# A change to a kernel

A Trainium2 kernel in raw Bass. Each change is traced through the code before it is run; then its result is given, and at the end why.

## The inputs

From the reference program:

~~~python
kernel_name = 'mk_decoder_postln_d4_seqx_r8_c3b6ec'
~~~

The reference program's inputs, by name, type and shape:

~~~text
x: float32 [8, 128, 256]
ctx_1024: float32 [8, 128, 128]
fside_BxSx2_0: float32 [8, 128, 2]
mask_BxS2_bf1: bool [8, 128]
L0_attn_Win: float32 [12320, 256]
L0_attn_Wout: float32 [256, 2048]
L0_attn_A_log: float32 [32]
L0_attn_dt_bias: float32 [32]
L0_attn_conv_w_x: float32 [32, 64, 4]
L0_attn_conv_w_b: float32 [32, 128, 4]
L0_attn_conv_w_c: float32 [32, 128, 4]
L0_xattn_Wq: float32 [256, 256]
L0_xattn_Wkv: float32 [128, 512]
L0_xattn_Wout: float32 [256, 256]
L0_xattn_bout: float32 [256]
L0_ffn_Wr: float32 [256, 8]
L0_ffn_br: float32 [8]
L0_ffn_Wd: float32 [8, 256, 16]
L0_ffn_bd: float32 [8, 16]
L0_ffn_Wu: float32 [8, 16, 256]
L0_ffn_bu: float32 [8, 256]
L1_attn_W_x: float32 [96, 256]
L1_attn_W_dt: float32 [256, 64]
L1_attn_b_dt: float32 [256]
L1_attn_A_log: float32 [256, 16]
L1_attn_D: float32 [256]
L1_xattn_Wq: float32 [256, 256]
L1_xattn_bq: float32 [256]
L1_xattn_Wk: float32 [128, 256]
L1_xattn_bk: float32 [256]
L1_xattn_Wv: float32 [128, 256]
L1_xattn_bv: float32 [256]
L1_xattn_Wkv_dca: float32 [128, 512]
L1_xattn_bkv_dca: float32 [512]
L1_xattn_qn_w: float32 [16]
L1_xattn_qn_b: float32 [16]
L1_xattn_kn_w: float32 [16]
L1_xattn_kn_b: float32 [16]
L1_xattn_kn_dca_w: float32 [16]
L1_xattn_kn_dca_b: float32 [16]
L1_xattn_Wo: float32 [256, 256]
L1_xattn_bo: float32 [256]
L1_ffn_w1: float32 [704, 256]
L1_ffn_w2: float32 [256, 704]
L1_ffn_w3: float32 [704, 256]
L2_attn_Wq: float32 [256, 256]
L2_attn_bq: float32 [256]
L2_attn_Wk: float32 [256, 256]
L2_attn_bk: float32 [256]
L2_attn_Wv: float32 [256, 256]
L2_attn_bv: float32 [256]
L2_attn_Wo: float32 [256, 256]
L2_attn_bo: float32 [256]
L2_xattn_Wq: float32 [256, 2048]
L2_xattn_Wk: float32 [128, 1024]
L2_xattn_Wv: float32 [128, 1024]
L2_xattn_Wo: float32 [2048, 256]
L2_ffn_weight: float32 [256, 256]
L2_ffn_scale: float32 [256]
L2_ffn_expert_masks: float32 [32, 256, 256]
L2_ffn_router_w: float32 [32, 256]
L3_attn_Wq: float32 [256, 256]
L3_attn_Wk: float32 [256, 256]
L3_attn_Wv: float32 [256, 256]
L3_attn_Wo: float32 [256, 256]
L3_xattn_Wq: float32 [256, 256]
L3_xattn_Wkv: float32 [128, 512]
L3_xattn_Wout: float32 [256, 256]
L3_xattn_bout: float32 [256]
L3_ffn_w_gate: float32 [704, 256]
L3_ffn_w_up: float32 [704, 256]
L3_ffn_w_down: float32 [256, 704]
L3_ffn_up_reorder_index: int32 [256]
L3_ffn_down_reorder_index: int32 [704]
~~~

## The kernel

This version passes the check below. Parts that the changes do not touch are left out, as marked.

~~~python
from collections import namedtuple
from contextlib import ExitStack
import numpy as np
import concourse.bass as bass
from concourse import mybir
F32 = mybir.dt.float32
F32R = mybir.dt.float32r
BF16 = mybir.dt.bfloat16
F16 = mybir.dt.float16
I32 = mybir.dt.int32
U16 = mybir.dt.uint16
ALU = mybir.AluOpType
ACT = mybir.ActivationFunctionType
AX = mybir.AxisListType
P = 128
B = 8
D = 256
DC = D // P
T = B * P
SSM_H = 32
DCA = 16
RANK, NS = 64, 16
HID = 704
# ... lines 24 to 28 left out
        self.sem = ctx.enter_context(nc.semaphore(name))
        self.base = 0
        self.here = 0
    def up(self, trips=1):
        self.here += trips
        return self.sem
    def at(self, n):
        return n + (self.base + CREDIT + 1)
    def close(self):
        self.base += self.here
        self.here = 0
class Chain:
    def __init__(self, nc, ctx, name):
        self.sem = ctx.enter_context(nc.semaphore(name))
        self.n = 0
        self.loop = None
    def then(self, eng, ins):
        self.n += 1
        ins.then_inc(self.sem, 1)
        eng.wait_ge(self.sem, self.n if self.loop is None else self.loop + self.n)
    def enter(self, i, per_trip):
        self.before, self.per_trip = self.n, per_trip
# ... lines 51 to 88 left out
SUBLAYERS = ["L0_attn", "L0_xattn", "L0_ffn", "L1_attn", "L1_xattn", "L1_ffn",
# ... lines 90 to 121 left out
        E, _, R = i[pre + "Wd"].shape
# ... lines 123 to 143 left out
    return np.concatenate([x, b, c], axis=1).transpose(0, 2, 1, 3)
def ssm_weights(w):
    n = SSM_H // 2
    wx, wz, wb, wc, _ = np.split(w, np.cumsum([SSM_H * 64, SSM_H * 64, SSM_H * P, SSM_H * P]))
# ... lines 148 to 158 left out
def constants():
# ... lines 160 to 164 left out
    angle = np.zeros((P, P), f)
    for q in range(2):
        angle[q] = np.where(c // 4 == q, freq[(c // 2) % 2], 0) * np.where(c % 2 == 0, -1, 1)
# ... lines 168 to 182 left out
def layout(parts):
    at, out = 0, {}
    for name, a in parts:
        out[name] = (at, a.shape[1])
        at += a.shape[1]
    return out, at
def joined(parts):
    return np.ascontiguousarray(np.concatenate([a if a.shape[0] == P else padded(a) for _, a in parts], axis=1))
ARENA = (4608, 10240)
# ... lines 192 to 198 stand in the diff
    "state_ready", "read_ready", "added", "mask_loaded0", "mask_loaded1", "mask_loaded2", "mask_loaded3",
    "expert_ready", "product_ready", "product_taken", "weights0", "weights1", "split_ready", "raw_ready", "tap_ready",
    "conv_ready", "conv_silu", "x_turned", "dtx_ready", "z_psum", "z_ready", "pair_ready", "decay_psum",
    "decays_ready", "cb_psum", "mixed_ready", "y_part", "y_copied", "square_ready", "gated_ready", "squares_summed",
# ... lines 203 to 206 left out
class Program:
    def __init__(self, nc, dram, layouts, out, ctx):
        self.nc, self.dram, self.layouts, self.out = nc, dram, layouts, out
        sb = lambda name, shape, dt=F32: ctx.enter_context(nc.sbuf_tensor(name, shape, dt))
        self.psum = ctx.enter_context(nc.psum_tensor("psum", [P, 8 * 512], F32))
        self.bank = [self.psum[:, n * 512:(n + 1) * 512] for n in range(8)]
        self.X = sb("X", [P, B, D])
        self.XT = sb("XT", [P, DC, T])
        self.ctxT = sb("ctxT", [P, T])
        self.arena = [sb(f"arena{n}", [P, ARENA[n]]) for n in range(2)]
        self.const = sb("const", [P, layouts["const"][1]])
        self.const16 = sb("const16", [P, 10 * P], BF16)
        self.cos = sb("cos", [P, T])
        self.sin = sb("sin", [P, T])
        self.tiny = sb("tiny", [P, 8])
        self.signals = {name: Signal(nc, ctx, name) for name in SIGNALS}
        self.s = namedtuple("Signals", SIGNALS)(*(self.signals[name] for name in SIGNALS))
        self.dve_chain = Chain(nc, ctx, "dve_chain")
        self.act_chain = Chain(nc, ctx, "act_chain")
        self.pool_chain = Chain(nc, ctx, "pool_chain")
        self.sub = 0
    def c(self, name):
        at, n = self.layouts["const"][0][name]
        return self.const[:, at:at + n]
    def c16(self, name):
        at, n = CONST16[name]
        return self.const16[:, at:at + n]
    def w(self, name):
        at, n = self.layouts[SUBLAYERS[self.sub]][0][name]
# ... lines 236 to 238 left out
    def close(self):
        for s in self.signals.values():
            s.close()
    def load_next(self, sync):
        nxt = self.sub + 1
        if nxt in self.subs and self.layouts[SUBLAYERS[nxt]][1]:
            n = self.layouts[SUBLAYERS[nxt]][1]
            sync.dma_start(self.arena[nxt % 2][:, :n], self.dram[SUBLAYERS[nxt]]).then_inc(
                self.s.weights_loaded.up(16), 16)
            self.weights_total = self.s.weights_loaded.at(self.s.weights_loaded.here - 1)
def prime(p, block):
    @block.sync
    def _(sync):
        for sig in p.signals.values():
# ... lines 253 to 272 stand in the diff
                cols = slice(q * P, (q + 1) * P)
# ... lines 274 to 286 stand in the diff
                if b % 2:
                    ins.then_inc(s.xT_psum.up(), 1)
        @block.scalar
        def _(act):
            for j in range(B // 2):
                act.wait_ge(s.xT_psum.sem, s.xT_psum.at(j))
                xT_out(nc.scalar.copy, p, j, p.bank[j])
    p.close()
# ... lines 295 to 300 stand in the diff
        sb = lambda name, shape, dt=F32: ctx.enter_context(nc.sbuf_tensor(f"{name}_{p.sub}", shape, dt))
        OT = sb("OT", [P, B, DC, P]) if O is not None else None
# ... lines 303 to 307 left out
        added = sb("added", [P, B, D]) if y is not None or O is not None else None
        J = B // 2
        src = p.X if added is None else added
        @block.sync
        def _(sync):
            if p.weights_total is not None:
                sync.wait_ge(s.weights_loaded.sem, p.weights_total)
            if last:
                for j in range(J):
                    sync.wait_ge(s.x_ready.sem, s.x_ready.at(j))
                    sync.wait_ge(s.x_odd_ready.sem, s.x_odd_ready.at(j))
                    sync.dma_start(p.out[:, 2 * j:2 * j + 2, :], p.X[:, 2 * j:2 * j + 2, :]).then_inc(s.stored.up(16), 16)
                sync.wait_ge(s.stored.sem, s.stored.at(s.stored.here - 1))
        @block.tensor
        def _(pe):
            def turn_O(j):
# ... lines 324 to 326 left out
                        ins = nc.tensor.transpose(bank[4 + j][:, k * P:(k + 1) * P], O[:, b, c * P:(c + 1) * P], p.c("ident"))
                ins.then_inc(s.oT_psum.up(), 1)
            def products(j):
                if O is not None:
                    pe.wait_ge(s.oT_ready.sem, s.oT_ready.at(j))
                if y is not None:
                    ins = y(j, bank)
                else:
                    wo = p.wc("wo", DC)
                    for b in (2 * j, 2 * j + 1):
                        for c in range(DC):
# ... lines 338 to 343 stand in the diff
                        k = b % 2 * DC + c
                        ins = nc.tensor.transpose(bank[4 + j][:, k * P:(k + 1) * P], p.X[:, b, c * P:(c + 1) * P], p.c("ident"))
                ins.then_inc(s.xT_psum.up(), 1)
            if O is not None:
# ... lines 348 to 357 left out
        def _(act):
            def O_out(j):
                act.wait_ge(s.oT_psum.sem, s.oT_psum.at(j))
                nc.scalar.copy(OT[:, 2 * j:2 * j + 2, :, :].rearrange("p b c t -> p (b c t)"), bank[4 + j][:, :]
                               ).then_inc(s.oT_ready.up(), 1)
# ... lines 363 to 366 left out
            for j in range(J + 2):
                if j < J:
                    if O is not None and j + 2 < J:
                        O_out(j + 2)
                    act.wait_ge(s.moments_ready.sem, s.moments_ready.at(j))
                    nc.scalar.activation(deviation[:, 2 * j:2 * j + 2], moments[:, 2 * j:2 * j + 2, 1], ACT.Sqrt, bias=p.tiny[:, 0:1]
                                         ).then_inc(s.deviation_ready.up(), 1)
                if 1 <= j <= J:
                    b = 2 * j - 1
                    act.wait_ge(s.shift_ready.sem, s.shift_ready.at(j - 1))
# ... lines 377 to 408 left out
        def _(pool):
            if bias is not None:
                both = bias.rearrange("p (o n) -> p o n", o=1).broadcast_to([P, 2, D])
                for j in range(J):
                    nc.gpsimd.tensor_tensor(p.X[:, 2 * j:2 * j + 2, :], p.X[:, 2 * j:2 * j + 2, :], both, ALU.add
                                            ).then_inc(s.bias_added.up(), 1)
# ... lines 415 to 420 left out
        for kind, _, eng in kinds:
# ... lines 422 to 433 left out
def project(p, QT, KT, V, rope, cross, scale, biased, heads):
    nc, s, bank = p.nc, p.s, p.bank
# ... lines 436 to 444 left out
    with ExitStack() as ctx, nc.Block(no_gpsimd_drain=True) as block:
        turned = ctx.enter_context(nc.sbuf_tensor(f"turned_{p.sub}", [P, 2, 512], F32))
# ... lines 447 to 451 left out
        def _(pool):
            nc.gpsimd.memset(by_head[:, :, :, 0, hd], 1.0)
            nc.gpsimd.memset(V[:, :, heads * (hd + 1):], 0.0)
        @block.sync
        def _(sync):
            p.load_next(sync)
# ... lines 458 to 475 left out
        def _(act):
            for n, name, k in tiles.of("act"):
                act.wait_ge(s.tile_ready.sem, s.tile_ready.at(n))
                if name == "wv":
                    ins = nc.scalar.copy(values(k), of_head(bank[n % 8][:, :]))
                else:
                    dst = (QT if name == "wq" else KT)[:, k[0], k[1] * 512:(k[1] + 1) * 512]
                    ins = nc.scalar.mul(dst, bank[n % 8][:, :], scale if name == "wq" else 1.0)
                ins.then_inc(s.tile_out_act.up(), 1)
# ... lines 485 to 510 left out
def attend(p, QT, KT, V, O, heads, causal=False, parts=((0, P),), beside=None):
    nc, s, bank = p.nc, p.s, p.bank
# ... lines 513 to 522 left out
    with ExitStack() as ctx, nc.Block(no_gpsimd_drain=True) as block:
        sb = lambda name, shape, dt=F32: ctx.enter_context(nc.sbuf_tensor(f"{name}_{p.sub}", shape, dt))
# ... lines 525 to 535 left out
        half = sb("half", [P, 2, D]) if np_ == 2 else None
# ... lines 537 to 540 left out
        turned = scores[0].bitcast(BF16)[:, 0:P]
        group = lambda r: slice(32 * r, 32 * r + 32)
        @block.sync
        def _(sync):
            sync.dma_start(pick_bits[:, :], p.dram["pick"][:, (np_ - 1) * 4 * P:np_ * 4 * P]).then_inc(s.loaded.up(16), 16)
# ... lines 546 to 562 left out
        def _(pe):
# ... lines 564 to 580 left out
                    ins = nc.tensor.matmul(score_bank(r)[:, :], p.c16("ident"), p.c16("after_row"), start=False, stop=True)
# ... lines 582 to 584 left out
                nc.tensor.transpose(turned, pieces[:, u % 2, :], p.c16("ident")).then_inc(s.limitsT_psum.up(), 1)
# ... lines 586 to 597 left out
                        nc.tensor.matmul(exponents[r][:, :], p.c16("ident"), p.c16("before_row"), start=False, stop=False)
            def limit(u):
                pe.wait_ge(s.limitsT_ready.sem, s.limitsT_ready.at(u))
                for slot in range(4):
                    cols = slice(slot * P, (slot + 1) * P)
# ... lines 603 to 621 left out
            def turn_read(u):
# ... lines 623 to 625 left out
                for k in range(np_):
                    for slot in range(4):
# ... lines 628 to 634 stand in the diff
                if here:
                    turn_limits(u)
# ... lines 637 to 679 left out
        def _(dve):
# ... lines 681 to 706 left out
            for u in range(U + 4):
# ... lines 708 to 713 left out
                if u < U:
# ... lines 715 to 718 left out
                    limit = limits[:, u % 2, :, :, :].rearrange("p r h k -> p r (h k)")
                    then(nc.vector.tensor_copy(piece[:, :, :, 0], limit))
# ... lines 721 to 764 stand in the diff
    with ExitStack() as ctx:
        sb = lambda name, shape, dt=F32: ctx.enter_context(nc.sbuf_tensor(f"{name}_{p.sub}", shape, dt))
        QT, KT, V = sb("QT", [P, DC, T]), sb("KT", [P, DC, T]), sb("V", [P, B, D + heads + 32])
        O = sb("O", [P, B, D])
        project(p, QT, KT, V, rope, cross, float((D // heads) ** -0.5), biased, heads)
        attend(p, QT, KT, V, O, heads, causal)
        epilogue(p, O=O, bias=p.w("bo") if rope or biased else None, last=p.last)
def two_part_attention(p):
    nc, s, bank = p.nc, p.s, p.bank
    H, hd = 16, 16
    n_main = P - DCA
    with ExitStack() as ctx:
        sb = lambda name, shape, dt=F32: ctx.enter_context(nc.sbuf_tensor(f"{name}_{p.sub}", shape, dt))
        QT, KT, V = sb("QT", [P, DC, T]), sb("KT", [P, DC, T]), sb("V", [P, B, 2 * (D + H) + 32])
        O = sb("O", [P, B, D])
        ternary = p.ternary
        with ExitStack() as inner:
# ... lines 782 to 791 left out
            with nc.Block(no_gpsimd_drain=True) as block:
                @block.sync
                def _(sync):
                    p.load_next(sync)
# ... lines 796 to 807 left out
                def _(pe):
                    wq = p.wc("wq", DC)
                    for n, (kind, k) in enumerate(tiles):
# ... lines 811 to 814 left out
                        for b in ((k,) if kind == "v" else (2 * k, 2 * k + 1)):
                            t = slice(b * P, (b + 1) * P)
                            dst = bank[n % 8][:, b % 2 * D:(b % 2 + 1) * D]
# ... lines 818 to 828 left out
                def _(dve):
                    for n, (kind, k) in enumerate(tiles):
# ... lines 831 to 835 left out
                        else:
                            bias = p.w("b" + kind).rearrange("p (o n) -> p o n", o=1).broadcast_to([P, 2, D])
# ... lines 838 to 903 left out
                                ins = nc.tensor.transpose(bank[n][:, at * P:(at + 1) * P], raw[k][:, b, c * P:(c + 1) * P], p.c("ident"))
# ... lines 905 to 908 left out
def grouped_attention(p):
    nc, s, bank = p.nc, p.s, p.bank
    H, KV = 16, 8
# ... lines 912 to 914 left out
        sb = lambda name, shape, dt=F32: ctx.enter_context(nc.sbuf_tensor(name, shape, dt))
# ... lines 916 to 936 left out
        wo = p.wc("wo", H)
# ... lines 938 to 941 left out
        scale = float(P ** -0.5)
        with nc.Block(no_gpsimd_drain=True) as block:
            @block.sync
            def _(sync):
                sync.dma_start(mask_u8[:, :], p.dram["mask_columns"]).then_inc(s.loaded.up(16), 16)
                sync.dma_start(row_u8[:, :], p.dram["mask_row"]).then_inc(s.loaded.up(16), 16)
                sync.dma_start(values[:, :, :], p.dram["ctx_rows"]).then_inc(s.loaded.up(16), 16)
            @block.gpsimd
            def _(pool):
                pool.wait_ge(s.loaded.sem, s.loaded.at(47))
                p.pool_chain.then(pool, nc.gpsimd.tensor_copy(mask[:, :], mask_u8[:, :]))
                nc.gpsimd.tensor_scalar(neg_row[:, :], row_u8[:, :], 1.0, -NEG, ALU.subtract, ALU.mult).then_inc(s.masked_ready.up(), 1)
                nc.gpsimd.tensor_tensor(values[:, :, :], values[:, :, :], mask[:, :].rearrange("p (b o) -> p b o", o=1).broadcast_to([P, B, P]), ALU.mult
                                        ).then_inc(s.operands_ready.up(), 1)
# ... lines 956 to 974 left out
            def _(act):
                nc.scalar.copy(XT_hi[:, :, :], p.XT[:, :, :]).then_inc(s.x_ready.up(), 1)
                for j in range(H // 2):
                    act.wait_ge(s.tile_ready.sem, s.tile_ready.at(j))
                    nc.scalar.activation(M[:, 0, 2 * j:2 * j + 2, :, :].rearrange("p h c n -> p (h c n)"), bank[j][:, :], ACT.Copy, scale=scale
                                         ).then_inc(s.tile_out_act.up(), 1)
                for j in range(0, H // 2, 2):
                    act.wait_ge(s.tile_ready.sem, s.tile_ready.at(H // 2 + j))
                    nc.scalar.copy(onward[:, 2 * j:2 * j + 2, :].rearrange("p h n -> p (h n)"), bank[j][:, :])
# ... lines 984 to 996 left out
        with nc.Block(no_gpsimd_drain=True) as block:
            @block.sync
            def _(sync):
                p.load_next(sync)
                for n, (at, cols, _, _, _) in enumerate(fp8.jobs):
                    if n >= 2:
                        sync.wait_ge(s.wq_ready.sem, s.wq_ready.at(n - 2))
                    sync.dma_start(stage[:, n % 2, :cols], p.dram["L3_ffn"][:, at:at + cols]).then_inc(staged[n % 2].up(16), 16)
# ... lines 1005 to 1034 left out
                        ins = nc.tensor.transpose(psumT[n % 2][:, h * P:(h + 1) * P], probs[:, n % 2, h, :], p.c("ident"))
# ... lines 1036 to 1131 left out
        sb = lambda name, shape, dt=F32: ctx.enter_context(p.nc.sbuf_tensor(name, shape, dt))
        where = p.layouts["L3_ffn"][0]
        self.jobs, self.at, total = [], [], 0
        for which, name in enumerate(("gate", "up", "down")):
# ... lines 1136 to 1142 left out
        self.by = sb("row_by", [P, len(self.jobs)])
# ... lines 1144 to 1148 left out
    then = lambda ins: p.dve_chain.then(dve, ins)
# ... lines 1150 to 1157 left out
    then = lambda ins: p.dve_chain.then(dve, ins)
# ... lines 1159 to 1168 left out
        by = xby[:, rows_].rearrange("p (b o) -> p b o", o=1).broadcast_to([P, 4, D])
        v4 = v.rearrange("p (b n) -> p b n", b=4)
        then(nc.vector.tensor_tensor(v4, p.X[:, rows_, :], by, ALU.mult))
        dst = xq[:, rows_, :].rearrange("p b n -> p (b n)")
# ... lines 1173 to 1179 left out
        sb = lambda name, shape, dt=F32: ctx.enter_context(p.nc.sbuf_tensor(name, shape, dt))
# ... lines 1181 to 1183 left out
        self.sums, self.scale, self.inv = sb("abs_sums", [P, 3]), sb("weight_scale", [P, 3]), sb("weight_inv", [P, 3])
        sub = SUBLAYERS.index("L1_ffn")
# ... lines 1186 to 1193 left out
        then = lambda ins: self.p.dve_chain.then(dve, ins)
# ... lines 1195 to 1201 left out
    nc, s, bank = p.nc, p.s, p.bank
    jobs, top = p.fp8.jobs, p.fp8.top
    with ExitStack() as ctx, nc.Block(no_gpsimd_drain=True) as block:
        sb = lambda name, shape, dt=F32: ctx.enter_context(nc.sbuf_tensor(name, shape, dt))
# ... lines 1206 to 1212 left out
        def _(sync):
            sync.dma_start(index[:, :], p.dram["down_index"]).then_inc(s.loaded.up(16), 16)
# ... lines 1215 to 1218 left out
                nc.vector.tensor_scalar(diag[:K, n, :], p.c("ident")[:K, :], top[:K, n:n + 1], None, ALU.mult).then_inc(s.wq_ready.up(), 1)
# ... lines 1220 to 1233 left out
                    ins = nc.tensor.transpose(wide(n % 2)[:m, k * P:k * P + K], p.fp8.of(n)[:, k * P:k * P + m], p.c16("ident")[:K, :K])
# ... lines 1235 to 1259 left out
def gated_ffn(p, fp8):
    nc, s, bank = p.nc, p.s, p.bank
    with ExitStack() as ctx:
        sb = lambda name, shape, dt=F32: ctx.enter_context(nc.sbuf_tensor(f"{name}_{p.sub}", shape, dt))
# ... lines 1264 to 1273 left out
        up = sb("up", [P, 2, HID])
# ... lines 1275 to 1290 left out
                def _(sync):
                    p.load_next(sync)
                @block.vector
                def _(dve):
                    then_x(dve)
# ... lines 1296 to 1302 left out
        with nc.Block(no_gpsimd_drain=True) as block:
# ... lines 1304 to 1331 left out
                        ins = nc.tensor.transpose(hT_psum[:KH[c], c * P:(c + 1) * P], hq[:, n % 2, c * P:c * P + KH[c]], p.c16("ident"))
# ... lines 1333 to 1370 left out
            def _(dve):
# ... lines 1372 to 1405 left out
                def turned(n):
                    r = n % 2
                    dve.wait_ge(s.hqT_psum.sem, s.hqT_psum.at(n))
                    if n >= 2:
                        dve.wait_ge(s.y_ready.sem, s.y_ready.at(n - 2))
                    nc.vector.tensor_scalar(hqT[:, r, :HC - 1, :].rearrange("p c t -> p (c t)"), hT_psum[:, :(HC - 1) * P], -128.0, None, ALU.max)
                    nc.vector.tensor_scalar(hqT[:KH[-1], r, HC - 1, :], hT_psum[:KH[-1], (HC - 1) * P:HC * P], -128.0, None, ALU.max
                                            ).then_inc(s.hqT_ready.up(), 1)
# ... lines 1414 to 1434 left out
def state_space(p):
    nc, s, bank = p.nc, p.s, p.bank
    PAIRS, TILES, TAPS = SSM_H // 2, 5, 4
    weights_here = (s.weights0, s.weights1)
    with ExitStack() as ctx:
        sb = lambda name, shape, dt=F32: ctx.enter_context(nc.sbuf_tensor("ssm_" + name, shape, dt))
        gated = sb("gated", [P, PAIRS, T])
        at = p.layouts[SUBLAYERS[p.sub + 1]][1]
# ... lines 1443 to 1450 left out
        with ExitStack() as inner:
# ... lines 1452 to 1462 left out
            late = spare(T)
# ... lines 1464 to 1476 left out
            with ExitStack() as first, nc.Block(no_gpsimd_drain=True) as block:
                z_split = [[first.enter_context(nc.sbuf_tensor(f"ssm_z{r}{k}", [P, T], F32R)) for k in range(2)] for r in range(2)]
                row = lambda t: t.rearrange("p (o n) -> p o n", o=1).broadcast_to([P, B, SSM_H])
                z_raw = [gated[:, 12 + g, :] for g in range(4)]
                z_bank = lambda n: bank[4 + n % 4]
                @block.sync
                def _(sync):
# ... lines 1484 to 1490 stand in the diff
                    for g in range(4):
# ... lines 1492 to 1502 left out
                def _(pe):
                    def project_z(g, b):
# ... lines 1505 to 1507 left out
                        if n == 0:
                            pe.wait_ge(s.x_ready.sem, s.x_ready.at(1))
# ... lines 1510 to 1512 left out
                        for kw, kx, c in products:
                            ins = nc.tensor.matmul(z_bank(n)[:, :], (XT_hi, XT_lo)[kx][:, c, b * P:(b + 1) * P],
# ... lines 1515 to 1520 stand in the diff
                                                   p.wc("w_dt", DC)[:, c, :], start=(c == 0), stop=(c == DC - 1))
                    ins.then_inc(s.tile_ready.up(), 1)
# ... lines 1523 to 1528 left out
                    ins.then_inc(s.tile_ready.up(), 1)
                    for n in range(16, 32):
                        project_z(n // 8, n % 8)
# ... lines 1532 to 1537 stand in the diff
                    act.wait_ge(s.ln_ready.sem, s.ln_ready.at(0))
                    nc.scalar.activation(u[:, :, :], u[:, :, :], ACT.Exp).then_inc(s.exp_ready.up(), 1)
# ... lines 1540 to 1544 left out
                @block.vector
                def _(dve):
# ... lines 1547 to 1552 stand in the diff
                    nc.vector.scalar_tensor_tensor(u[:, :, :], raw_dt[:, :, :], -1.0, raw_dt[:, :, :], ALU.mult, ALU.min
                                                   ).then_inc(s.ln_ready.up(), 1)
# ... lines 1555 to 1563 left out
                    dve.wait_ge(s.tile_ready.sem, s.tile_ready.at(1))
# ... lines 1565 to 1587 left out
            with nc.Block(no_gpsimd_drain=True) as block:
                @block.sync
                def _(sync):
                    def load(m, r, has_a, has_b, has_next, trips):
                        for half in range(2) if has_a else ():
# ... lines 1593 to 1597 left out
                            src = p.dram["ssm_in"][bass.ds(m, 1), half, :, :, :n].rearrange("o p c n -> (o p) c n")
# ... lines 1599 to 1601 left out
                def _(pool):
# ... lines 1603 to 1616 left out
                    def step(m, r, has_a, has_b, has_next, trips):
# ... lines 1618 to 1628 left out
                        if has_b:
                            pool.wait_ge(s.y_copied.sem, s.y_copied.at(m + -1))
                            here = gated[:, bass.ds(m + -1, 1), :].rearrange("p o n -> p (o n)")
# ... lines 1632 to 1658 left out
                            nc.tensor.matmul(to[:, :], p.c16("ident"), p.c16("before_row"), start=True, stop=False)
# ... lines 1660 to 1683 left out
                                ins = nc.tensor.transpose(bank[6 + half][:, b % 4 * P:(b % 4 + 1) * P], xs[:, b * P:(b + 1) * P], p.c("ident"))
# ... lines 1685 to 1721 left out
                def _(act):
                    def step(m, r, has_a, has_b, has_next, trips):
# ... lines 1724 to 1728 left out
                        def silu(m, r, tile):
# ... lines 1730 to 1732 left out
                            dst = xs[:, :] if tile == 0 else bc[r][tile - 1][:, :]
# ... lines 1734 to 1825 left out
            p.close()
        scaled = sb("scaled", [P, 2, T])
        scaledT = [sb(f"scaledT{k}", [P, 2, B, P], F32R) for k in range(2)]
        wo_part = [sb(f"wo{k}", [P, 2, D], F32R) for k in range(2)]
# ... lines 1830 to 1840 stand in the diff
                    p.pool_chain.then(pool, nc.gpsimd.tensor_tensor(halves(wo_part[0][:, n % 2, :]), halves(wo[:, n, :]), two, ALU.mult))
                    nc.gpsimd.tensor_tensor(wo_part[1][:, n % 2, :], wo[:, n, :], wo_part[0][:, n % 2, :].bitcast(F32), ALU.subtract
                                            ).then_inc(s.split_ready.up(), 1)
            @block.vector
            def _(dve):
                then = lambda ins: p.dve_chain.then(dve, ins)
                nc.vector.memset(zeros[:, :], 0.0).then_inc(s.added.up(), 1)
                nc.vector.tensor_scalar(squares[:, :, :], squares[:, :, :], 1.0 / 64, 1e-6, ALU.mult, ALU.add
                                        ).then_inc(s.moments_ready.up(), 1)
                dve.wait_ge(s.deviation_ready.sem, s.deviation_ready.at(0))
                then(nc.vector.reciprocal(squares[:, :, :], squares[:, :, :]))
                def scale(n):
                    if n >= 2:
                        dve.wait_ge(s.oT_psum.sem, s.oT_psum.at(n - 2))
# ... lines 1855 to 1862 stand in the diff
                    if n >= 2:
                        dve.wait_ge(s.pv_done.sem, s.pv_done.at(n - 2))
                    nc.vector.tensor_tensor(scaledT[1][:, n % 2, :, :].rearrange("p b t -> p (b t)"), turned(n),
                                            scaledT[0][:, n % 2, :, :].rearrange("p b t -> p (b t)").bitcast(F32), ALU.subtract
# ... lines 1867 to 1872 stand in the diff
                    for c in range(DC):
                        at = b % 2 * D + c * P
                        nc.tensor.matmul(bank[b // 2][:, at:at + P], p.XT[:, c, b * P:(b + 1) * P], p.c("ident"), start=(at == 0), stop=False)
                def turn(n):
# ... lines 1877 to 1879 left out
                    for b in range(B):
# ... lines 1881 to 1886 stand in the diff
                    pe.wait_ge(s.split_ready.sem, s.split_ready.at(n))
# ... lines 1888 to 1893 left out
                pe.wait_ge(s.added.sem, s.added.at(0))
                for j in range(B // 2):
                    ins = nc.tensor.matmul(bank[j][:, :], p.c16("ident"), zeros[:, :], start=False, stop=True)
                ins.then_inc(s.y_ready.up(), 1)
            @block.scalar
            def _(act):
                act.wait_ge(s.moments_ready.sem, s.moments_ready.at(0))
                nc.scalar.activation(squares[:, :, :], squares[:, :, :], ACT.Sqrt).then_inc(s.deviation_ready.up(), 1)
                for n in range(PAIRS):
                    act.wait_ge(s.oT_psum.sem, s.oT_psum.at(n))
# ... lines 1904 to 1909 stand in the diff
        epilogue(p, last=p.last)
def low_rank_experts(p):
    nc, s, bank = p.nc, p.s, p.bank
    E, R, K = 8, 16, 2
    BONUS = 3.0 * (1.0 - 1 / 625)
    with ExitStack() as ctx:
        sb = lambda name, shape, dt=F32: ctx.enter_context(nc.sbuf_tensor(name, shape, dt))
# ... lines 1917 to 1929 left out
        with nc.Block(no_gpsimd_drain=True) as block:
            @block.gpsimd
            def _(pool):
                nc.gpsimd.memset(spaced[:, :, :, :], 0.0).then_inc(s.operands_ready.up(), 1)
            @block.sync
            def _(sync):
                p.load_next(sync)
# ... lines 1937 to 1955 left out
                    ins = nc.tensor.transpose(bank[5 + b // 4][:, b % 4 * P:(b % 4 + 1) * P], h[:, b, :], p.c("ident"))
                ins.then_inc(s.hT_psum.up(), 1)
            @block.scalar
            def _(act):
                act.wait_ge(s.dt_ready.sem, s.dt_ready.at(0))
                nc.scalar.activation(gates[:, :, :], logits[:, :, :], ACT.Exp).then_inc(s.exp_ready.up(), 1)
                act.wait_ge(s.hT_psum.sem, s.hT_psum.at(0))
                nc.scalar.copy(gatesT[:, :, :].rearrange("p h t -> p (h t)"), bank[3][:, :2 * P])
                act.wait_ge(s.hT_psum.sem, s.hT_psum.at(1))
                nc.scalar.copy(hT[:, :, :].rearrange("p b t -> p (b t)"), p.psum[:, 5 * 512:7 * 512])
# ... lines 1966 to 2017 left out
    nc, s, bank = p.nc, p.s, p.bank
# ... lines 2019 to 2021 left out
        sb = lambda name, shape, dt=F32: ctx.enter_context(nc.sbuf_tensor(name, shape, dt))
# ... lines 2023 to 2030 left out
        with ExitStack() as inner, nc.Block(no_gpsimd_drain=True) as block:
# ... lines 2032 to 2039 left out
            def _(sync):
                p.load_next(sync)
            @block.tensor
            def _(pe):
                for b in range(B):
                    for c in range(DC):
                        ins = nc.tensor.matmul(bank[0][:, b * E:(b + 1) * E], p.XT[:, c, b * P:(b + 1) * P], router[:, c, :],
                                               start=(c == 0), stop=(c == DC - 1))
                ins.then_inc(s.tile_ready.up(), 1)
            @block.scalar
            def _(act):
                act.wait_ge(s.dt_ready.sem, s.dt_ready.at(0))
                nc.scalar.activation(probs[:, :, :], logits[:, :, :], ACT.Exp).then_inc(s.exp_ready.up(), 1)
# ... lines 2053 to 2080 left out
            def _(sync):
                with sync.Fori(0, trips) as i:
                    for r in range(4):
                        sync.wait_ge(s.expert_ready.sem, s.expert_ready.at(i * 4 + (r - 4)))
                        sync.dma_start(mask[:, r, :], p.dram["expert_masks"][bass.ds(i * 4 + r, 1), :, :, :].rearrange(
                            "o p c n -> (o p) (c n)")).then_inc(mask_loaded[r].up(16 * trips), 16)
# ... lines 2087 to 2111 left out
            def _(dve):
                with dve.Fori(0, trips) as i:
                    for r in range(4):
                        e = i * 4 + r
                        for b in range(B):
                            dve.wait_ge(s.product_ready.sem, s.product_ready.at(e * B + b))
                            dve.wait_ge(s.product_taken.sem, s.product_taken.at(e * B + (b - B)))
                            nc.vector.scalar_tensor_tensor(acc[:, b, :], bank[b][:, :D], gate[:, r % 2, b:b + 1], acc[:, b, :],
                                                           ALU.mult, ALU.add).then_inc(s.product_taken.up(trips), 1)
# ... lines 2121 to 2123 left out
            def _(dve):
                scale = p.w("scale").rearrange("p (o n) -> p o n", o=1).broadcast_to([P, B, D])
                p.dve_chain.then(dve, nc.vector.tensor_tensor(acc[:, :, :], acc[:, :, :], scale, ALU.mult))
                nc.vector.tensor_tensor(p.X[:, :, :], p.X[:, :, :], acc[:, :, :], ALU.add)
        p.close()
        epilogue(p, last=p.last)
def selective_scan(p):
    nc, s, bank = p.nc, p.s, p.bank
    with ExitStack() as ctx:
# ... lines 2133 to 2156 left out
            def _(sync):
                p.load_next(sync)
# ... lines 2159 to 2180 left out
            def _(pool):
                for k, v in enumerate([a for a, _ in quadratics] + [offset]):
                    ins = nc.gpsimd.memset(shifts[:, k:k + 1], v)
                ins.then_inc(s.terms_ready.up(), 1)
                nc.gpsimd.tensor_copy(selector[:, :, :], p.c("third")[:96, :2 * NS].rearrange("p (n o) -> p n o", o=1).broadcast_to([96, 2 * NS, P])
                                      )
                nc.gpsimd.tensor_tensor(read[:, 0, :, :], p.XT[:, :, :], p.w("d").rearrange("p (c o) -> p c o", o=1).broadcast_to([P, DC, T]),
                                        ALU.mult).then_inc(s.selector_ready.up(), 1)
# ... lines 2189 to 2251 left out
            def _(pool):
                with pool.Fori(0, trips) as i:
                    for r in range(2):
                        n = i * 2 + r
                        for c in range(DC):
                            if c == 0:
                                pool.wait_ge(s.b_ready.sem, s.b_ready.at(n))
                            pool.wait_ge(s.state_ready.sem, s.state_ready.at(n * 2 + (c - 2)))
                            nc.gpsimd.tensor_tensor(fed[:, c, :], dtx[:, c, :], b_all[:, r, :], ALU.mult).then_inc(s.input_ready.up(trips), 1)
# ... lines 2261 to 2326 left out
        with nc.Block(no_gpsimd_drain=True) as block:
            @block.tensor
            def _(pe):
                for b in range(B):
                    for c in range(DC):
                        k = b % 2 * DC + c
                        ins = nc.tensor.transpose(bank[b // 2][:, k * P:(k + 1) * P], xy[:, c, b * P:(b + 1) * P], p.c("ident"))
                    if b % 2:
                        ins.then_inc(s.xT_psum.up(), 1)
            @block.scalar
            def _(act):
                for j in range(B // 2):
                    act.wait_ge(s.xT_psum.sem, s.xT_psum.at(j))
                    nc.scalar.copy(p.X[:, 2 * j:2 * j + 2, :].rearrange("p b n -> p (b n)"), bank[j][:, :])
# ... lines 2341 to 2361 left out
def build(nc, dram, layouts, out, subs):
    with ExitStack() as ctx:
        p = Program(nc, dram, layouts, out, ctx)
        p.subs, p.sub, p.weights_total = subs, subs[0], None
# ... lines 2366 to 2375 stand in the diff
                kept = ctx.enter_context(ExitStack())
                p.ternary = TernaryWeights(p, kept)
            if SUBLAYERS[sub] == "L2_xattn":
                p.fp8 = QuantisedWeights(p, ctx)
            p.last = sub == subs[-1]
            name = SUBLAYERS[sub]
# ... lines 2382 to 2392 left out
def kernel(**inputs):
# ... lines 2394 to 2398 left out
    layouts = {name: layout(parts) for name, parts in packs.items()}
# ... lines 2400 to 2405 left out
    dram = {name: nc.dram_tensor(f"in_{name}", a.shape, mybir.dt.from_np(a.dtype), kind="ExternalInput").ap()
# ... lines 2407 to 2411 left out
~~~

## The check

Each version is built for the chip and then run in the instruction-level simulator with its race detector on. The run must end, and the outputs must be finite and agree with the reference within bounds. A version can fail by a data race, a semaphore race, a deadlock, NaN or inf, wrong values, a read of memory that it has not written, or a refusal by the build. The simulator fills memory that was never written with NaN and refuses most reads of bytes that still belong to an earlier tile.

## Change 1, to the kernel above

~~~diff
--- before.py
+++ after.py
@@ -192,7 +192,7 @@
 SIGNALS = (
     "weights_loaded", "loaded", "tile_ready", "tile_out_act", "tile_out_dve", "scores_ready", "negmax_ready",
     "probs_ready", "probsT_psum", "probsT_ready", "pv_done", "operands_ready", "out_ready", "y_ready",
-    "moments_ready", "deviation_ready", "bias_added", "relu_ready", "terms_ready", "term_product", "factor_ready", "shift_ready", "x_odd_ready", "x_ready", "xT_psum", "oT_psum", "oT_ready", "stored",
+    "moments_ready", "deviation_ready", "bias_added", "angle_ready", "const_loaded", "wo_loaded", "rest_loaded", "first_loaded", "relu_ready", "terms_ready", "term_product", "factor_ready", "shift_ready", "x_odd_ready", "x_ready", "xT_psum", "oT_psum", "oT_ready", "stored",
     "scaled_ready", "xqT_psum", "xqT_ready", "gu_ready", "gu_taken", "gate_scaled", "silu_ready", "hq_ready",
     "hqT_psum", "hqT_ready", "gates_ready", "exp_ready", "h_ready", "hT_psum", "dt_ready", "ln_ready",
     "selector_ready", "bc_out", "centred", "squared", "b_spread", "c_spread", "b_ready", "decay_ready", "input_ready",
@@ -253,20 +253,23 @@
             sync.sem_inc(sig.sem, CREDIT)
 def load_inputs(p, x, const):
     nc, s = p.nc, p.s
+    x_loaded = (s.loaded, s.rest_loaded)
+    late = sum(p.layouts[SUBLAYERS[0]][0]["wo"])
     with nc.Block(no_gpsimd_drain=True) as block:
         @block.sync
         def _(sync):
-            for dst, src in ((p.X[:, :, :], x), (p.const[:, :], const)):
-                sync.dma_start(dst, src).then_inc(s.loaded.up(16), 16)
-            n = p.layouts[SUBLAYERS[p.sub]][1]
-            if n:
-                sync.dma_start(p.arena[p.sub % 2][:, :n], p.dram[SUBLAYERS[p.sub]]).then_inc(s.loaded.up(16), 16)
-            sync.wait_ge(s.loaded.sem, s.loaded.at(s.loaded.here - 1))
+            sync.dma_start(p.const[:, :], const).then_inc(s.const_loaded.up(16), 16)
+            for half in range(2):
+                four = slice(4 * half, 4 * half + 4)
+                sync.dma_start(p.X[:, four, :], x[:, four, :]).then_inc(x_loaded[half].up(16), 16)
+            n = p.layouts[SUBLAYERS[0]][1]
+            sync.dma_start(p.arena[0][:, late:n], p.dram[SUBLAYERS[0]][:, late:n]).then_inc(s.first_loaded.up(16), 16)
+            p.first_total = s.first_loaded.at(15)
         @block.vector
         def _(dve):
             for n, v in enumerate((1e-5, 1e-6, np.pi / 2)):
                 nc.vector.memset(p.tiny[:, n:n + 1], float(v))
-            dve.wait_ge(s.loaded.sem, s.loaded.at(s.loaded.here - 1))
+            dve.wait_ge(s.const_loaded.sem, s.const_loaded.at(15))
             nc.vector.tensor_copy(p.c16("ident"), p.c("ident"))
             nc.vector.tensor_copy(p.c16("ones"), p.c("ones"))
             for q in range(4):
@@ -274,13 +277,12 @@
                 p.dve_chain.then(dve, nc.vector.tensor_tensor(p.c16("after_row")[:, cols], p.c("up_to"), p.c("ident"), ALU.subtract))
                 nc.vector.tensor_scalar(p.c16("after_row")[:, cols], p.c16("after_row")[:, cols], NEG, None, ALU.mult)
                 nc.vector.tensor_scalar(p.c16("before_row")[:, cols], p.c("up_to"), -NEG, NEG, ALU.mult, ALU.add)
-    p.close()
-def transpose_x(p):
-    nc, s = p.nc, p.s
-    with nc.Block(no_gpsimd_drain=True) as block:
         @block.tensor
         def _(pe):
+            pe.wait_ge(s.const_loaded.sem, s.const_loaded.at(15))
             for b in range(B):
+                if b % 4 == 0:
+                    pe.wait_ge(x_loaded[b // 4].sem, x_loaded[b // 4].at(15))
                 for c in range(DC):
                     ins = nc.tensor.transpose(p.bank[b // 2][:, (b % 2 * DC + c) * P:(b % 2 * DC + c + 1) * P],
                                               p.X[:, b, c * P:(c + 1) * P], p.c("ident"))
@@ -295,6 +297,9 @@
 def xT_out(copy, p, j, bank):
     dst = p.XT[:, :, 2 * j * P:(2 * j + 2) * P].rearrange("p c (b t) -> p b c t", b=2)
     return copy(dst, bank[:, :].rearrange("p (b c t) -> p b c t", b=2, c=DC))
+def hold_clock(p, bank, times):
+    for _ in range(times):
+        p.nc.tensor.matmul(bank[:, :], p.c16("ident"), p.c16("after_row"), start=True, stop=True)
 def epilogue(p, O=None, y=None, bias=None, last=False):
     nc, s, bank = p.nc, p.s, p.bank
     with ExitStack() as ctx, nc.Block(no_gpsimd_drain=True) as block:
@@ -338,6 +343,8 @@
                             ins = nc.tensor.matmul(bank[j][:, b % 2 * D:(b % 2 + 1) * D], OT[:, b, c, :], wo[:, c, :], start=(c == 0), stop=(c == DC - 1))
                 ins.then_inc(s.y_ready.up(), 1)
             def turn_x(j):
+                if added is None:
+                    hold_clock(p, bank[0], (6, 3, 3, 2)[j])
                 for b, ready in ((2 * j, s.x_ready), (2 * j + 1, s.x_odd_ready)):
                     pe.wait_ge(ready.sem, ready.at(j))
                     for c in range(DC):
@@ -628,7 +635,10 @@
                         ins = nc.tensor.transpose(turned_bank(k)[:, slot * P:(slot + 1) * P], heads_read[:, u % 2, k, slot, :], p.c("ident"))
                 ins.then_inc(s.read_turned.up(), 1)
             for r in range(4):
+                if r % 2 == 0:
+                    hold_clock(p, bank[7], (6, 0, 4)[r])
                 score(0, r)
+            hold_clock(p, bank[7], 7)
             pe.wait_ge(s.loaded.sem, s.loaded.at(15))
             for u in range(U + 2):
                 more, here = u + 1 < U, u < U
@@ -721,44 +731,6 @@
                     nc.vector.tensor_tensor(piece[:, :, :, 1], limit, piece[:, :, :, 0], ALU.subtract).then_inc(s.limits_ready.up(), 1)
                     if beside is not None:
                         beside(dve, u)
-    p.close()
-def rope_tables(p, pos, ctxT):
-    nc, s, bank = p.nc, p.s, p.bank
-    with ExitStack() as ctx, nc.Block(no_gpsimd_drain=True) as block:
-        sb = lambda name, shape, dt=F32: ctx.enter_context(nc.sbuf_tensor(name, shape, dt))
-        position = sb("position", [2, T])
-        turns = sb("turns", [P, T])
-        angle = sb("angle", [P, T])
-        @block.sync
-        def _(sync):
-            sync.dma_start(position[:, :], pos).then_inc(s.loaded.up(16), 16)
-            sync.dma_start(p.ctxT[:, :], ctxT).then_inc(s.weights_loaded.up(16), 16)
-            sync.wait_ge(s.weights_loaded.sem, s.weights_loaded.at(15))
-        @block.tensor
-        def _(pe):
-            pe.wait_ge(s.loaded.sem, s.loaded.at(15))
-            for half in range(2):
-                ins = nc.tensor.matmul(bank[half][:, :], p.c("angle")[0:2, :], position[:, half * 512:(half + 1) * 512],
-                                       start=True, stop=True)
-            ins.then_inc(s.tile_ready.up(), 1)
-        @block.vector
-        def _(dve):
-            then = lambda ins: p.dve_chain.then(dve, ins)
-            dve.wait_ge(s.tile_ready.sem, s.tile_ready.at(0))
-            for half in range(2):
-                cols = slice(half * 512, (half + 1) * 512)
-                then(nc.vector.tensor_scalar(turns[:, cols], bank[half][:, :], float(1 / (2 * np.pi)), 12582912.0, ALU.mult, ALU.add))
-                then(nc.vector.tensor_scalar(turns[:, cols], turns[:, cols], -12582912.0, None, ALU.add))
-                then(nc.vector.scalar_tensor_tensor(angle[:, cols], turns[:, cols], -6.28125, bank[half][:, :], ALU.mult, ALU.add))
-                then(nc.vector.scalar_tensor_tensor(angle[:, cols], turns[:, cols], float(6.28125 - 2 * np.pi), angle[:, cols], ALU.mult, ALU.add))
-                then(nc.vector.tensor_scalar(angle[:, cols], angle[:, cols], -3.1415925, 3.1415925, ALU.max, ALU.min))
-                ins = nc.vector.scalar_tensor_tensor(turns[:, cols], angle[:, cols], -1.0, angle[:, cols], ALU.mult, ALU.max)
-            ins.then_inc(s.x_ready.up(), 1)
-        @block.scalar
-        def _(act):
-            act.wait_ge(s.x_ready.sem, s.x_ready.at(0))
-            nc.scalar.activation(p.sin[:, :], angle[:, :], ACT.Sin)
-            nc.scalar.activation(p.cos[:, :], turns[:, :], ACT.Sin, bias=p.tiny[:, 2:3], scale=-1.0)
     p.close()
 def attention_sublayer(p, heads, rope=False, cross=False, biased=False, causal=False):
     nc = p.nc
@@ -1484,7 +1456,10 @@
                     for g in range(4):
                         landed = s.loaded if g == 0 else s.weights0
                         sync.dma_start(z_raw[g].rearrange("p (c n) -> p c n", c=DC), p.dram["ssm_z"][g]).then_inc(landed.up(16), 16)
+                    n = PAIRS * D
+                    sync.dma_start(p.arena[0][:, :n], p.dram[SUBLAYERS[0]][:, :n]).then_inc(s.wo_loaded.up(16), 16)
                     p.load_next(sync)
+                wo_total = s.wo_loaded.at(15)
                 @block.gpsimd
                 def _(pool):
                     ones8 = p.c("ones").rearrange("p (o n) -> p o n", o=1).broadcast_to([P, 8, P])
@@ -1515,6 +1490,7 @@
                                                    z_split[g % 2][kw][:, :].rearrange("p (c n) -> p c n", c=DC)[:, c, :],
                                                    start=(kw, kx, c) == products[0], stop=(kw, kx, c) == products[-1])
                         ins.then_inc(s.z_psum.up(), 1)
+                    pe.wait_ge(s.first_loaded.sem, p.first_total)
                     for b in range(B):
                         for c in range(DC):
                             ins = nc.tensor.matmul(bank[0][:, b * SSM_H:(b + 1) * SSM_H], p.XT[:, c, b * P:(b + 1) * P],
@@ -1532,6 +1508,7 @@
                 @block.scalar
                 def _(act):
                     nc.scalar.copy(XT_hi[:, :, :], p.XT[:, :, :]).then_inc(s.x_ready.up(), 1)
+                    act.wait_ge(s.first_loaded.sem, p.first_total)
                     nc.scalar.activation(a[:, :], p.w("a_log"), ACT.Exp).then_inc(s.exp_ready.up(), 1)
                     act.wait_ge(s.loaded.sem, s.loaded.at(15))
                     nc.scalar.copy(z_split[0][0][:, :], z_raw[0]).then_inc(s.hq_ready.up(), 1)
@@ -1547,6 +1524,7 @@
                     then = lambda ins: p.dve_chain.then(dve, ins)
                     dve.wait_ge(s.x_ready.sem, s.x_ready.at(0))
                     nc.vector.tensor_tensor(XT_lo[:, :, :], p.XT[:, :, :], XT_hi[:, :, :].bitcast(F32), ALU.subtract).then_inc(s.x_ready.up(), 1)
+                    dve.wait_ge(s.first_loaded.sem, p.first_total)
                     dve.wait_ge(s.tile_ready.sem, s.tile_ready.at(0))
                     then(nc.vector.tensor_tensor(raw_dt[:, :, :], bank[0][:, :B * SSM_H].rearrange("p (b h) -> p b h", b=B),
                                                  row(p.w("dt_bias")), ALU.add))
@@ -1830,11 +1808,21 @@
         zeros = sb("zeros", [P, 512], BF16)
         wo = p.wc("wo", PAIRS)
         turned = lambda n: p.psum[:, (4 + 2 * (n % 2)) * 512:(6 + 2 * (n % 2)) * 512]
+        position = sb("position", [2, T])
+        turns = sb("turns", [P, T])
+        angle = sb("angle", [P, T])
         with nc.Block(no_gpsimd_drain=True) as block:
+            @block.sync
+            def _(sync):
+                sync.dma_start(position[:, :], p.dram["pos"]).then_inc(s.loaded.up(16), 16)
+                sync.wait_ge(s.gated_ready.sem, s.gated_ready.at(-1))
+                sync.dma_start(p.ctxT[:, :], p.dram["ctxT"]).then_inc(s.const_loaded.up(16), 16)
+                sync.wait_ge(s.const_loaded.sem, s.const_loaded.at(15))
             @block.gpsimd
             def _(pool):
                 two = p.c("ones").rearrange("p (o n) -> p o n", o=1).broadcast_to([P, 2, P])
                 halves = lambda a: a.rearrange("p (o n) -> p o n", o=2)
+                pool.wait_ge(s.wo_loaded.sem, wo_total)
                 for n in range(PAIRS):
                     if n >= 2:
                         pool.wait_ge(s.pv_done.sem, s.pv_done.at(n - 2))
@@ -1855,8 +1843,24 @@
                     nc.vector.tensor_tensor(
                         scaled[:, n % 2, :].rearrange("p (k n) -> p k n", n=64), gated[:, n, :].rearrange("p (k n) -> p k n", n=64),
                         squares[:, n, :].rearrange("p (k o) -> p k o", o=1).broadcast_to([P, 2 * B, 64]), ALU.mult).then_inc(s.scaled_ready.up(), 1)
+                def turning(n):
+                    if n == 4:
+                        then(nc.vector.tensor_scalar(turns[:, :], angle[:, :], float(1 / (2 * np.pi)), 12582912.0, ALU.mult, ALU.add))
+                    if n == 5:
+                        then(nc.vector.tensor_scalar(turns[:, :], turns[:, :], -12582912.0, None, ALU.add))
+                    if n == 6:
+                        then(nc.vector.scalar_tensor_tensor(angle[:, :], turns[:, :], -6.28125, angle[:, :], ALU.mult, ALU.add))
+                    if n == 7:
+                        then(nc.vector.scalar_tensor_tensor(angle[:, :], turns[:, :], float(6.28125 - 2 * np.pi), angle[:, :], ALU.mult, ALU.add))
+                    if n == 8:
+                        then(nc.vector.tensor_scalar(angle[:, :], angle[:, :], -3.1415925, 3.1415925, ALU.max, ALU.min))
+                    if n == 9:
+                        nc.vector.scalar_tensor_tensor(turns[:, :], angle[:, :], -1.0, angle[:, :], ALU.mult, ALU.max
+                                                       ).then_inc(s.angle_ready.up(), 1)
                 dve.wait_ge(s.gated_ready.sem, s.gated_ready.at(-1))
                 scale(0)
+                dve.wait_ge(s.tile_ready.sem, s.tile_ready.at(0))
+                then(nc.vector.tensor_copy(angle[:, :], turned(1)))
                 scale(1)
                 for n in range(PAIRS):
                     dve.wait_ge(s.oT_ready.sem, s.oT_ready.at(n))
@@ -1867,6 +1871,7 @@
                                             ).then_inc(s.hqT_ready.up(), 1)
                     if n + 2 < PAIRS:
                         scale(n + 2)
+                    turning(n)
             @block.tensor
             def _(pe):
                 for b in range(B):
@@ -1881,6 +1886,11 @@
                         ins = nc.tensor.transpose(turned(n)[:, b * P:(b + 1) * P], scaled[:, n % 2, b * P:(b + 1) * P], p.c("ident"))
                     ins.then_inc(s.oT_psum.up(), 1)
                 turn(0)
+                pe.wait_ge(s.loaded.sem, s.loaded.at(15))
+                for half in range(2):
+                    ins = nc.tensor.matmul(turned(1)[:, half * 512:(half + 1) * 512], p.c("angle")[0:2, :], position[:, half * 512:(half + 1) * 512],
+                                           start=True, stop=True)
+                ins.then_inc(s.tile_ready.up(), 1)
                 for n in range(PAIRS):
                     if n + 1 < PAIRS:
                         turn(n + 1)
@@ -1904,6 +1914,9 @@
                     if n >= 2:
                         act.wait_ge(s.pv_done.sem, s.pv_done.at(n - 2))
                     nc.scalar.copy(scaledT[0][:, n % 2, :, :].rearrange("p b t -> p (b t)"), turned(n)).then_inc(s.oT_ready.up(), 1)
+                act.wait_ge(s.angle_ready.sem, s.angle_ready.at(0))
+                nc.scalar.activation(p.sin[:, :], angle[:, :], ACT.Sin)
+                nc.scalar.activation(p.cos[:, :], turns[:, :], ACT.Sin, bias=p.tiny[:, 2:3], scale=-1.0)
                 act.wait_ge(s.y_ready.sem, s.y_ready.at(0))
                 nc.scalar.copy(p.X[:, :, :].rearrange("p b n -> p (b n)"), p.psum[:, 0:4 * 512])
         p.close()
@@ -2366,10 +2379,7 @@
         with nc.Block(no_gpsimd_drain=True) as block:
             prime(p, block)
         load_inputs(p, dram["x"], dram["const"])
-        transpose_x(p)
         for sub in subs:
-            if sub == max(1, subs[0]):
-                rope_tables(p, dram["pos"], dram["ctxT"])
             p.sub = sub
             p.weights_total = None
             if SUBLAYERS[sub] == "L1_xattn":
~~~

### Trace

1. Hunks in diff order.
 - SIGNALS: five new semaphores.
 - `load_inputs`: absorbs `transpose_x`. Const goes on `const_loaded`, X in halves on `loaded`/`rest_loaded`, and arena[0] `[late:n]` on `first_loaded`.
 - `hold_clock`: dummy matmuls, into bank 0 in `epilogue` and bank 7 in `attend`.
 - `rope_tables`: removed.
 - First state-space block: loads arena[0] `[:, :n]` on `wo_loaded`; PE, ACT and DVE wait for `first_loaded`.
 - Last state-space block: three buffers, loads of `position` and `ctxT`, angle matmuls into `turned(1)`, `turning`, and the Sin activations.
 - `build`: two calls dropped.

2. Counts in `load_inputs`. `at(n)` is `n + base + CREDIT + 1`, so with base 0 `at(15)` is CREDIT+16: credit plus one full DMA. `const_loaded`, `loaded`, `rest_loaded` and `first_loaded` each get exactly one DMA of 16 in this block, so no other increment can satisfy a wait early. The Trainium skill says only the full 16 means that all data has landed, and each wait asks for the full 16. New names are in SIGNALS, so `prime` credits them too.

3. Do all readers of X and const have cover? PE waits for const, then at b=0 for `loaded` and at b=4 for `rest_loaded`. The halves 0..3 and 4..7 match these b. DVE waits for const before the copies into const16. PE's transposes use fp32 `p.c("ident")`, not const16, so DVE's conversion in the same block is no input to them. ACT's copies wait for `xT_psum.at(j)`, and the increment follows odd b, after both batches of bank j. The sync engine no longer waits, but PE has waited for all of X and const before this block ends, so later blocks follow. Covered.

4. Weights of sublayer 0. `late` is the start plus width of "wo". `p.wc("wo", PAIRS)` is 16 × 256 = 4096 columns, and the later load writes `[:, :4096]`. With wo at column 0 the two DMAs are disjoint and cover all of `[0, n)`. The order of the pack is left out; the code is consistent with wo first. `p.first_total` is taken when `here` is 16 and base 0, so it remains absolute after `close()`.

5. Who reads `[late:n]`? PE reads `w_dt` after its new wait; ACT reads `a_log` after its wait; DVE reads `dt_bias` after its wait. Pool's printed operand is `p.c("ones")`, which is const; its remaining lines are left out. Later blocks follow three engines that have waited. wo is read by Pool in the last block (`halves(wo[:, n, :])` and the subtract), after `pool.wait_ge(s.wo_loaded.sem, wo_total)`. `wo_total` is computed after the `up(16)` in the sync body and before `p.close()`, in the function's scope, so the closure sees CREDIT+16.

6. `turned(1)` in the last block is banks 6 and 7. PE order: `turn(0)` into banks 4, 5; wait `loaded.at(15)`; two matmuls, one 512-column bank each, `start=True`; `tile_ready`; then `turn(1)` into banks 6, 7. Can `turn(1)` overwrite the angles before they are copied? DVE runs `scale(0)`, waits `tile_ready.at(0)`, copies `turned(1)` under `then`, and only then issues `scale(1)`, which increments `scaled_ready`. The opening of `turn` is left out, but its operand `scaled[:, n % 2, ...]` is what `scaled_ready` announces, and that increment comes after the copy has completed. No bank is shared between PE and DVE at that point.

7. Is there a cycle? `turn(0)` needs `scale(0)`, which stands before DVE's new wait. The angle matmul needs only that and the position DMA. DVE then proceeds to `scale(1)`. ACT's n=0 copy needs `turn(0)`. No engine waits for something behind its own blocked instruction. `angle_ready` comes at n=9 and ACT waits for it only after its 16 copies, while PE's last steps need nothing from Sin. The graph is acyclic.

8. `turning` by hand. n=4: turns from angle, chained. n=5: turns in place, chained. n=6 and 7: angle from turns and angle, chained. n=8: clamp, chained. n=9: turns = max(-angle, angle), with `angle_ready` on that instruction. The Trainium skill warns that a same-engine read after write needs a semaphore; each producer here has the chain's wait. At n=10 and 15 nothing writes angle or turns. Formula and constants equal the removed ones, with the copied angle in place of PSUM. ACT reads both after `angle_ready`. `p.tiny[:, 2:3]` still holds pi/2.

9. `ctxT`, `cos`, `sin` are now written before the sublayer ends. If the earlier block used them as scratch, is an undrained Pool instruction still there? The ctxT DMA waits `gated_ready.at(-1)`, all earlier gated increments. The Sin writes follow DVE, which waited the same. `position` is loaded without that wait into bytes that `inner` had freed; whether Pool's last operands lie there depends on lines left out. The neighbouring `memset(zeros)` also has no such wait. This stays a modest risk of a race. The sync engine waits for `const_loaded.at(15)`; base is 16 after the first close, so it needs CREDIT+32: correct. ctxT is therefore complete before the next sublayer.

10. Space in the last block, in bytes: X 8192, XT 8192, ctxT 4096, arenas 59392, const16 2560, cos and sin 8192, tiny 32, gated 65536, scaled 8192, scaledT 16384, wo_part 4096, zeros 1024, new 12288. The sum is 198176 against about 208 KiB usable; const remains, with about 14,600 to spare. Const's width is left out, yet a handful of 128-column tables is 512 bytes each. It appears to fit.

11. `hold_clock` operands: stationary bf16 ident 128 columns, moving bf16 `after_row` 512 columns, fp32 bank of 512: legal, one bank, both written in `load_inputs`. In `epilogue` it runs only when `added is None`, so O and y are both None; the transposes go to `bank[4 + j]`, and bank 0 holds no products. Earlier readers of bank 0 belong to a closed block. Tuple `(6, 3, 3, 2)[j]` covers j 0..3.

12. In `attend`, indices r=0 and r=2 of `(6, 0, 4)` are valid. After score(0, 3), seven more matmuls write bank 7 with `start=True`. If bank 7 held a score bank, they would destroy it or collide with its reader. The bank assignment is left out. The printed loop reads out only later, and `turned_bank` is first needed after `read_copied`; nothing printed gives bank 7 to a score or exponent before the loop. This is the least visible point.

13. Weighing: the traced accesses close. The riskiest visible one is the angle use of banks 6 and 7, closed by `then(nc.vector.tensor_copy(angle[:, :], turned(1)))` ahead of `scale(1)`. Residual risks are bank 7 in `attend` and the unguarded `position` load, both possible races. The forecast is a pass.

Verdict before the run: it passes the check (chance of passing: 76 in 100).

### Result

The version passed the check.

## Why change 1 passed

A near version failed with a semaphore race:

~~~text
SemaphoreRace: PE (I-204) waits for semaphore $101 loaded >= 32, which can be met by SP (I-173) (incremented it to 32) and also by SP (I-174) (incremented it to 48): on hardware the wait may pass after either.
~~~

From that version to this one (the hunks that bear on the fault; 6 others are left out):

~~~diff
--- before.py
+++ after.py
@@ -193,5 +193,5 @@
     "weights_loaded", "loaded", "tile_ready", "tile_out_act", "tile_out_dve", "scores_ready", "negmax_ready",
     "probs_ready", "probsT_psum", "probsT_ready", "pv_done", "operands_ready", "out_ready", "y_ready",
-    "moments_ready", "deviation_ready", "bias_added", "angle_ready", "const_loaded", "wo_loaded", "relu_ready", "terms_ready", "term_product", "factor_ready", "shift_ready", "x_odd_ready", "x_ready", "xT_psum", "oT_psum", "oT_ready", "stored",
+    "moments_ready", "deviation_ready", "bias_added", "angle_ready", "const_loaded", "wo_loaded", "rest_loaded", "first_loaded", "relu_ready", "terms_ready", "term_product", "factor_ready", "shift_ready", "x_odd_ready", "x_ready", "xT_psum", "oT_psum", "oT_ready", "stored",
     "scaled_ready", "xqT_psum", "xqT_ready", "gu_ready", "gu_taken", "gate_scaled", "silu_ready", "hq_ready",
     "hqT_psum", "hqT_ready", "gates_ready", "exp_ready", "h_ready", "hT_psum", "dt_ready", "ln_ready",
@@ -254,4 +254,5 @@
 def load_inputs(p, x, const):
     nc, s = p.nc, p.s
+    x_loaded = (s.loaded, s.rest_loaded)
     late = sum(p.layouts[SUBLAYERS[0]][0]["wo"])
     with nc.Block(no_gpsimd_drain=True) as block:
@@ -261,8 +262,8 @@
             for half in range(2):
                 four = slice(4 * half, 4 * half + 4)
-                sync.dma_start(p.X[:, four, :], x[:, four, :]).then_inc(s.loaded.up(16), 16)
+                sync.dma_start(p.X[:, four, :], x[:, four, :]).then_inc(x_loaded[half].up(16), 16)
             n = p.layouts[SUBLAYERS[0]][1]
-            sync.dma_start(p.arena[0][:, late:n], p.dram[SUBLAYERS[0]][:, late:n]).then_inc(s.weights_loaded.up(16), 16)
-            p.weights_total = s.weights_loaded.at(15)
+            sync.dma_start(p.arena[0][:, late:n], p.dram[SUBLAYERS[0]][:, late:n]).then_inc(s.first_loaded.up(16), 16)
+            p.first_total = s.first_loaded.at(15)
         @block.vector
         def _(dve):
@@ -282,5 +283,5 @@
             for b in range(B):
                 if b % 4 == 0:
-                    pe.wait_ge(s.loaded.sem, s.loaded.at(b * 4 + 15))
+                    pe.wait_ge(x_loaded[b // 4].sem, x_loaded[b // 4].at(15))
                 for c in range(DC):
                     ins = nc.tensor.transpose(p.bank[b // 2][:, (b % 2 * DC + c) * P:(b % 2 * DC + c + 1) * P],
~~~

The place most easily broken is the split load of X. PE transposes batches 0 to 3 while the second half may still be in flight, so the wait for the first half needs a count that the second half's DMA, which nothing orders after that wait or after the first DMA's increments, cannot meet. `x_loaded = (s.loaded, s.rest_loaded)` gives it: the halves increment different semaphores by 16, and PE waits `x_loaded[b // 4].at(15)`, the full 16 of that DMA alone.

The near version put both halves on `s.loaded` and waited `s.loaded.at(b * 4 + 15)`. Its message says PE's wait for `loaded >= 32` can be met by I-173 (to 32) and by I-174 (to 48); these are likely the two X DMAs. The Trainium skill's page on DMA states the rule: two DMAs in flight on one semaphore can meet a wait before the first has fully landed, because the second's early engine completions fill the count. That agrees with the message.

The same diff moves the first weights from `weights_loaded`, which `load_next` also increments, to `first_loaded`. The message does not name that semaphore, so what this move prevents is not shown by a run of its own.

On a chip. No chip run of this version is shown, and a pass in the simulator leaves that open.

The trace in hindsight. The forecast was right. Step 2 decided it: one DMA of 16 per semaphore in `load_inputs`, each wait for the full 16. Step 3 tied the halves to b=0 and b=4.

Step 9 stands at "The neighbouring `memset(zeros)` also has no such wait": the printed body issues it before DVE's `gated_ready` wait.

Step 4 (pack order), step 9 (Pool's last operands), step 10 (const's width) and step 12 (bank 7 in `attend`) rested on left-out lines. The pass settles all four for the simulator and build: no race was reported on `position` or bank 7, and the space sufficed.

To carry over. When one DMA is split so that consumers can start on the first part, check that each part in flight that the wait does not count is on another semaphore, or is ordered after the wait or after the increments that the wait counts, and that the wait asks for the full 16 of each part it counts.
